# A change to a kernel

A Trainium2 kernel in raw Bass. Each change is traced through the code before it is run; then its result is given, and at the end why.

## The inputs

From the reference program:

~~~python
kernel_name = 'mk_gnn_ffn_d4_gnn_r32_3b1894'
~~~

The reference program's inputs, by name, type and shape:

~~~text
x: float32 [256, 768]
src: int32 [8192]
dst: int32 [8192]
edge_type_34: int32 [8192]
L0_gnn_W1: float32 [768, 6144]
L0_gnn_a_src1: float32 [8, 768]
L0_gnn_a_dst1: float32 [8, 768]
L0_gnn_b1: float32 [6144]
L0_gnn_W2: float32 [6144, 768]
L0_gnn_a_src2: float32 [1, 768]
L0_gnn_a_dst2: float32 [1, 768]
L0_gnn_b2: float32 [768]
L0_ffn_fc1_w: float32 [96, 768]
L0_ffn_fc1_b: float32 [96]
L0_ffn_fc2_w: float32 [768, 96]
L0_ffn_fc2_b: float32 [768]
L0_ffn_gate_pair: float32 [6, 2, 768]
L0_ffn_atom_in_w: float32 [5, 96, 768]
L0_ffn_atom_in_b: float32 [5, 96]
L0_ffn_atom_out_w: float32 [5, 768, 96]
L0_ffn_atom_out_b: float32 [5, 768]
L0_ffn_balance_bias: float32 [6, 2]
L1_gnn_W1: float32 [768, 6144]
L1_gnn_a_src1: float32 [8, 768]
L1_gnn_a_dst1: float32 [8, 768]
L1_gnn_b1: float32 [6144]
L1_gnn_W2: float32 [6144, 768]
L1_gnn_a_src2: float32 [1, 768]
L1_gnn_a_dst2: float32 [1, 768]
L1_gnn_b2: float32 [768]
L1_ffn_W1: float32 [512, 768]
L1_ffn_b1: float32 [512]
L1_ffn_W2: float32 [768, 512]
L1_ffn_b2: float32 [768]
L1_ffn_Wo: float32 [768, 768]
L1_ffn_bo: float32 [768]
L1_ffn_gamma: float32 [768]
L1_ffn_beta: float32 [768]
L2_gnn_W: float32 [768, 768]
L2_gnn_b: float32 [768]
L2_ffn_router_w: float32 [768, 8]
L2_ffn_router_b: float32 [8]
L2_ffn_w1: float32 [8, 768, 64]
L2_ffn_w2: float32 [8, 768, 64]
L2_ffn_w3: float32 [8, 64, 768]
L3_gnn_W_rel: float32 [34, 768, 768]
L3_gnn_W_root: float32 [768, 768]
L3_gnn_b_rgcn: float32 [768]
L3_gnn_W_gcn: float32 [768, 768]
L3_gnn_b_gcn: float32 [768]
L3_ffn_Wr: float32 [768, 8]
L3_ffn_br: float32 [8]
L3_ffn_W1: float32 [8, 768, 96]
L3_ffn_b1: float32 [8, 96]
L3_ffn_W2: float32 [8, 96, 768]
L3_ffn_b2: float32 [8, 768]
L3_ffn_ln_g: float32 [768]
L3_ffn_ln_b: float32 [768]
~~~

## The kernel

This version passes the check below. Parts that the changes do not touch are left out, as marked.

~~~python
from contextlib import ExitStack, contextmanager
import numpy as np
import concourse.bass as bass
from concourse import mybir
FP32 = mybir.dt.float32
BF16 = mybir.dt.bfloat16
FP32R = mybir.dt.float32r
INT32 = mybir.dt.int32
UINT32 = mybir.dt.uint32
ALU = mybir.AluOpType
ACT = mybir.ActivationFunctionType
AX = mybir.AxisListType
P = 128
N = 256
M = N // P
D = 768
K = D // P
# ... lines 18 to 22 left out
REL = 34
HALF = D // 2
# ... lines 25 to 30 left out
NCLS, ATOMS, FH = 6, 5, 96
INNER = 512
EXP2, HID2 = 8, 64
EXP3, HID3 = 8, 96
# ... lines 35 to 43 left out
        before = self.n
# ... lines 45 to 49 left out
def gnn_ffn_kernel(nc, t):
    ctx = ExitStack()
    with ctx:
# ... lines 53 to 59 left out
        x_sb = sb("x_sb", [P, M, D])
        xT_hi = sb("xT_hi", [P, K, N], FP32R)
        xT_lo = sb("xT_lo", [P, K, N], FP32R)
# ... lines 63 to 67 left out
        h_sb = z_b[:, :, :].rearrange("p (m a) n -> p m (a n)", m=M)
# ... lines 69 to 73 left out
        ge = spare[:, 0:M * EXP3 * (HID3 + 1)].rearrange("p (m e h) -> p m e h", m=M, e=EXP3)
        a_bc = sb("a_bc", [P, 2, D])
        gamma_bc, beta_bc = a_bc[:, 0, :], a_bc[:, 1, :]
# ... lines 77 to 116 left out
        stats = sb("stats", [P, M, 2, 6])
        mv = sb("mv", [P, M, 2])
        std = sb("std", [P, M])
        rstd = sb("rstd", [P, M])
# ... lines 121 to 128 left out
        rw_hi = sb("rw_hi", [P, K * 8], FP32R)
        rw_lo = sb("rw_lo", [P, K * 8], FP32R)
        rb = sb("rb", [P, 8])
        lg = sb("lg", [P, 16, M, 8])
# ... lines 133 to 149 left out
        bank = [ctx.enter_context(nc.psum_tensor(f"bank{i}", [P, 512], FP32)) for i in range(8)]
# ... lines 151 to 157 left out
        w_used = sem("w_used")
# ... lines 159 to 172 left out
        ln_var, ln_std, ln_xn, ln_t, ln_high, ln_low = [sem("ln_" + s) for s in ("var", "std", "xn", "t", "high", "low")]
# ... lines 174 to 178 left out
        sum_mm, att2_mm, out_ready = sem("sum_mm"), sem("att2_mm"), sem("out_ready")
        f_mm = [sem(f"ffn{s}_mm") for s in range(4)]
        f_act = [sem(f"ffn{s}_act") for s in range(4)]
        f_dve = [sem(f"ffn{s}_dve") for s in range(4)]
        atoms_kept, atoms_t = sem("atoms_kept"), sem("atoms_t")
        g_mm, g_kept, g_high, g_low, g_out = [sem("gcn_" + s) for s in ("mm", "kept", "high", "low", "out")]
        rw_high, rw_low = sem("rw_high"), sem("rw_low")
        r_count, r_mm, r_high, r_low, r_out, r_acc = [sem("rel_" + s) for s in ("count", "mm", "high", "low", "out", "acc")]
# ... lines 187 to 189 left out
        stored = sem("stored")
        C_GAT, C_FFN0, C_FFN1, C_GCN2, C_FFN2, C_ROOT, C_REL, C_GCN3, C_FFN3 = (0, 20), 18, 38, 41, 42, 45, 46, 81, 82
        def nth(c):
            return c - 1 if c < C_GAT[1] else c - 3
        NTH_GAT = (0, 18)
        def half_of(c):
            return (c + 1) % 2 if c in (C_FFN0, C_FFN0 + 1) else c % 2
        SHAPES = {C_FFN0: (P, (3, 3), (ATOMS + 1) * FH), C_FFN0 + 1: (FH + 1, (3, 3), D), C_FFN1: (P, (3, 3), INNER),
                  C_FFN1 + 1: (P, (3, 1), D), C_FFN2: (P, (3, 3), INNER), C_FFN2 + 1: (P, (3, 3), INNER),
                  C_FFN2 + 2: (P, (3, 1), D), C_FFN3 + 1: (HID3 + 1, (3, 3), D), C_FFN3 + 2: (HID3 + 1, (1, 1), D)}
        WHOLE = (P, (3, 3), D)
        def used(c):
            return c + 3
# ... lines 203 to 206 left out
        def flat(ap):
            return ap.rearrange("p a b -> p (a b)")
        NODE_BANKS = [[(3, 0, 512, 0), (5, 0, 256, 512)], [(6, 0, 512, 0), (7, 0, 256, 512)]]
        SUM_BANKS = [[(0, 0, 512, 0), (2, 0, 256, 512)], [(1, 0, 512, 0), (2, 256, 512, 512)]]
        TURNED = [((2, 3), (1, 4)), ((0, 1), (4, 2)), ((0, 1), (2, 4)), ((0, 1), (2, 4)), ((0, 1), (2, 4)), ((2, 4), (6, 7)),
                  ((0, 1), (4, 3)), ((4, 7), (1, 6)), ((2, 4), (6, 7))]
        AGG_BANKS = [[(3, 0, 512, 0), (5, 0, 256, 512)], [(0, 0, 512, 0), (1, 0, 256, 512)]]
        def turned_half(buf, m, half):
            return buf[:, 3 * half:3 * half + 3, m * P:(m + 1) * P]
        def turned_bank(i, m, half):
            return bank[TURNED[i][m][half]][:, 0:3 * P].rearrange("p (k n) -> p k n", k=3)
# ... lines 218 to 223 stand in the diff
        REL_T = [(hid_hi, hid_lo), (xT_hi, xT_lo)]
        block = ctx.enter_context(nc.Block())
        @block.sync
        def _(sp):
            sp.dma_start(x_sb[:, :, :], row_tiles(t["x"], P)).then_inc(ld_x, 16)
            for j, name in enumerate(("src", "dst", "edge_type_34")):
                sp.dma_start(edge_i[:, j, :], t[name]).then_inc(ld_edge, 16)
            def load(n, dram, shape=WHOLE):
                rows_, tiles, cols = shape
                even = rows_ - rows_ % 16
                for p in range(2):
                    part = row_tiles(dram, rows_)[:, p * tiles[0]:p * tiles[0] + tiles[p], :]
                    sp.wait_ge(w_high[p], n)
                    sp.wait_ge(w_low[p], n)
                    sp.dma_start(w_in[0:even, p, 0:tiles[p], 0:cols], part[0:even]).then_inc(w_full[p], 16)
                    if even < rows_:
                        sp.dma_start(w_in[even:rows_, p, 0:tiles[p], 0:cols], part[even:rows_]).then_inc(w_row[p], 16)
            def load_chunk(c, dram):
                load(nth(c), dram, SHAPES.get(c, WHOLE))
            def gat(layer):
                w1, w2, n0 = t[f"L{layer}_gnn_W1"], t[f"L{layer}_gnn_W2"], NTH_GAT[layer]
                load(n0 + 1, w1[:, 0:D])
                if layer == 0:
                    sp.wait_ge(zeroed, 1)
                    sp.dma_start(table.rearrange("(p t) n -> p t n", p=P),
                                 zrow[:, :].unsqueeze(1).to_broadcast([P, ROWS // P, N])).then_inc(cleared, 16)
                with sp.Fori(0, HEADS - 1) as h:
# ... lines 251 to 262 left out
            load_chunk(C_FFN2 + 1, t["L2_ffn_w2"])
            load_chunk(C_FFN2 + 2, t["L2_ffn_w3"])
            load_chunk(C_ROOT, t["L3_gnn_W_root"])
            with sp.Fori(0, REL) as r:
                load(r + nth(C_REL), t["L3_gnn_W_rel"][bass.ds(r * D, D), :])
            load_chunk(C_GCN3, t["L3_gnn_W_gcn"])
# ... lines 269 to 278 stand in the diff
            pool.memset(zrow[:, :], 0.0).then_inc(zeroed, 1)
            pool.memset(ones[:, :], 1.0).then_inc(consts, 1)
            pool.memset(zero[:, :], 0.0).then_inc(consts, 1)
            pool.memset(hat[:, :], 1.0).then_inc(w_used, 2)
            pool.memset(first[:, :], 0.0).then_inc(b_taken, 1)
# ... lines 284 to 331 left out
            for p in range(2):
# ... lines 333 to 338 left out
                if p == 0:
                    pool.wait_ge(e_added, 16 * ET + 16)
                    pool.wait_ge(r_count, REL - 1)
# ... lines 342 to 346 left out
        def _(pe):
            def mm(out, lhsT, rhs, start=True, stop=True, **kw):
                return pe.matmul(out, lhsT, rhs, start=start, stop=stop, **kw)
            def mm3(outs, lhsT, start, stop, **kw):
                for a in range(2):
                    for out, rhs in outs:
                        for b in range(2 - a):
                            last = mm(out, lhsT[a], rhs[b], start and a + b == 0, stop and a == 1, **kw)
                return last
            def part(hi, lo, *idx):
                return hi[idx], lo[idx]
# ... lines 358 to 360 left out
            def chunk(c):
                weights(nth(c))
# ... lines 363 to 366 left out
            def idle(b, n):
                for _ in range(n):
                    mm(bank[b][:, :], zero[:, 0:P], zero[:, :])
# ... lines 370 to 377 left out
            def of_tile(i, m):
                def ready(k):
                    if m == 0 and k % 3 == 0:
                        pe.wait_ge(ln_low, 4 * i + k // 3 + 1)
                    if m == 1 and k == 0:
                        pe.wait_ge(ln_low, 4 * i + 4)
                    if m == 0 and k == 4 and i > 0:
                        turn_tile(i, 1)
                return ready
            def of_both(i):
                def ready(k):
                    if k % 3 == 0:
                        pe.wait_ge(ln_low, 4 * i + 3 + k // 3)
                return ready
            def pair(mark, before, k):
                if k % 2 == 0:
                    pe.wait_ge(mark, before + k // 2 + 1)
            def nodes(m, banks, lhs, rhs, ready=lambda k: None):
                n = len(lhs)
                for k in range(n):
                    ready(k)
                    last = mm3([(bank[b][:, c0:c1], rhs(k, o, o + c1 - c0)) for (b, c0, c1, o) in banks[m]],
                               lhs[k], k == 0, k == n - 1)
                return last
            def node_tile(hi, lo, m, ks):
                return [(hi[:, k, m * P:(m + 1) * P], lo[:, k, m * P:(m + 1) * P]) for k in range(ks)]
            def of_w(half, rows_=P):
                return lambda k, c0, c1: (w_hi[0:rows_, half, k, c0:c1], w_lo[0:rows_, half, k, c0:c1])
# ... lines 406 to 421 left out
            def gat(layer, between=lambda: None):
                c0, n0, b0 = C_GAT[layer], NTH_GAT[layer], layer * HEADS
                def up(h, n, first=False):
                    for m, banks in ((0, (5, 6)), (1, (3, 4))):
# ... lines 426 to 437 left out
                        last.then_inc(*((h_mm, 1) if m == 0 else (w_used, 2 if first else 1)))
                def down(h, n, i0, i1):
# ... lines 440 to 448 left out
                    if i1 == M * K:
                        last.then_inc(w_used, 1)
                def down_last(h, n):
# ... lines 452 to 454 left out
                    for j in range(3):
# ... lines 456 to 458 left out
                        for m, (b, c0_, c1, o) in SUMMED:
# ... lines 460 to 465 left out
                            if b == 1:
                                last.then_inc(w_used, 2)
# ... lines 468 to 510 left out
            def count():
                pe.wait_ge(ln_low, 4)
# ... lines 513 to 534 left out
            for k in range(K):
                if k % 3 == 0:
                    pe.wait_ge(ln_low, 4 + k // 3 + 1)
                last = mm3([(bank[3][0:NCLS, 0:ATOMS * FH], of_w(1)(k, FH, (ATOMS + 1) * FH))],
                           part(xT_hi, xT_lo, slice(0, P), k, slice(0, NCLS)), k == 0, k == K - 1)
            last.then_inc(f_mm[0], 1)
# ... lines 541 to 544 left out
            last.then_inc(w_used, 1)
# ... lines 546 to 553 left out
            pe.wait_ge(f_dve[0], 3)
            mm(bank[5][0:FH + 1, 0:2 * NCLS], ones[0:NCLS, 0:FH + 1], flat(wdiag[:, :, :])).then_inc(f_mm[0], 1)
            idle(0, 19)
            pe.wait_ge(f_dve[0], 7)
            chunk(C_FFN0 + 1)
            hid0 = [part(hid_hi, hid_lo, slice(0, FH + 1), 0, slice(m * P, (m + 1) * P)) for m in range(M)]
            nodes(0, NODE_BANKS, [hid0[0]] + [(ZT[0][:, d * P:(d + 1) * P], ZT[1][:, d * P:(d + 1) * P]) for d in range(ATOMS)],
                  of_w(0, FH + 1)).then_inc(f_mm[0], 1)
            pe.wait_ge(e_cntT_low, 1)
            nodes(1, NODE_BANKS, [hid0[1]], of_w(0, FH + 1)).then_inc(w_used, 1)
# ... lines 564 to 578 left out
            chunk(C_FFN1)
            columns(INNER // P, 0, xT_hi, xT_lo, K, 3, (f_mm[1], w_used), of_both(3))
            chunk(C_FFN1 + 1)
            columns(K, 1, hid_hi, hid_lo, INNER // P, 5, (f_mm[1], f_mm[1], w_used), lambda k: pair(f_dve[1], 0, k))
            chunk(C_FFN1 + 2)
            nodes(0, NODE_BANKS, node_tile(xT_hi, xT_lo, 0, K), of_w(0), lambda k: pair(f_dve[1], 2, k)).then_inc(f_mm[1], 1)
            nodes(1, NODE_BANKS, node_tile(xT_hi, xT_lo, 1, K), of_w(0)).then_inc(w_used, 1)
            def gcn(s, half, c, i, n):
                turn_tile(i, 0, n)
                idle(TURNED[i][1][0], 2)
                chunk(c)
                nodes(0, NODE_BANKS, node_tile(xT_hi, xT_lo, 0, K), of_w(half), of_tile(i, 0)).then_inc(g_mm, 1)
                nodes(1, NODE_BANKS, node_tile(xT_hi, xT_lo, 1, K), of_w(half), of_tile(i, 1)).then_inc(w_used, 1)
                pe.wait_ge(e_cntT_low, 1)
                for sm in range(M):
                    idle(AGG_BANKS[1][0][0], 0 if sm else 2)
                    pe.wait_ge(g_low, 2 * s + sm + 1)
                    for m in range(M):
                        last = mm3([(bank[b][:, c0:c1], of_h(sm, o, o + c1 - c0)) for (b, c0, c1, o) in AGG_BANKS[m]],
                                   part(cntT_hi, cntT_lo, slice(0, P), sm, slice(m * P, (m + 1) * P)), sm == 0, sm == M - 1,
# ... lines 599 to 611 stand in the diff
            def gated(m, half, ready):
                for k in range(K):
                    ready(k)
                    last = mm3([(bank[((3, 5), (4, 7))[m][half]][:, :], of_w(half)(k, 0, INNER))],
# ... lines 616 to 624 stand in the diff
            pe.wait_ge(x_many, 1)
            mm(bank[1][:, 0:2], ones[:, :], many[:, 0:2]).then_inc(x_type, 1)
            for m in range(M):
                idle(2, 4 if m else 0)
                pe.wait_ge(f_dve[2], 2 + m)
                for j in range(2):
                    for k in (2 * j, 2 * j + 1):
                        last = pe.transpose(bank[3 + j][:, (k % 2) * N + m * P:(k % 2) * N + (m + 1) * P],
                                            flat(neg_b[:, 2 * m:2 * m + 2, :])[:, k * P:(k + 1) * P], ident[:, :])
                    if m == 1:
                        last.then_inc(f_mm[2], 1)
            chunk(C_FFN2 + 2)
            nodes(0, NODE_BANKS, node_tile(hid_hi, hid_lo, 0, INNER // P), of_w(0), lambda k: pair(f_dve[2], 3, k)).then_inc(f_mm[2], 1)
            nodes(1, NODE_BANKS, node_tile(hid_hi, hid_lo, 1, INNER // P), of_w(0)).then_inc(w_used, 1)
            pe.wait_ge(x_rows, 1)
            turn_tile(6, 0, 3)
            idle(4, 2)
            def product(m, lhs, half, ready=lambda k: None):
                for k in range(K):
                    ready(k)
                    last = mm3([(bank[b][:, c0:c1], of_w(half)(k, o, o + c1 - c0)) for (b, c0, c1, o) in REL_BANKS[m]],
# ... lines 646 to 648 left out
            product(0, node_tile(xT_hi, xT_lo, 0, K), 1, of_tile(6, 0)).then_inc(r_out, 1)
            product(1, node_tile(xT_hi, xT_lo, 1, K), 1, of_tile(6, 1)).then_inc(w_used, 1)
# ... lines 651 to 659 left out
            def excess():
                pe.wait_ge(r_count, REL + 1)
# ... lines 662 to 668 left out
            def relation(r, half, following):
                pe.wait_ge(r_low, r * 3 + 3)
                weights(r + nth(C_REL))
                pe.wait_ge(r_acc, r * 2 + 1)
                product(0, node_tile(*REL_T[half], 0, K), half).then_inc(r_out, 1)
                following()
                pe.wait_ge(r_acc, r * 2 + 2)
                product(1, node_tile(*REL_T[half], 1, K), half).then_inc(w_used, 1)
            pe.wait_ge(x_low, 1)
            mean(0, 0)
            idle(7, 7)
            with pe.Fori(0, REL // 2 - 1) as i:
                relation(i * 2, 0, lambda: mean(i * 2 + 1, 1))
                relation(i * 2 + 1, 1, lambda: mean(i * 2 + 2, 0))
            relation(REL - 2, 0, lambda: mean(REL - 1, 1))
            relation(REL - 1, 1, excess)
            pe.wait_ge(r_low, REL * 3 + 3)
            weights(REL + nth(C_REL))
            pe.wait_ge(r_acc, REL * 2 + 1)
            product(0, node_tile(*REL_T[0], 0, K), 0).then_inc(w_used, 1)
            gcn(1, 1, C_GCN3, 7, 2)
# ... lines 690 to 714 stand in the diff
            act.dma_start(b1c[:, 0, :], t["L0_gnn_b1"]).then_inc(ld_const, 16)
            act.dma_start(b1c[:, 1, :], t["L1_gnn_b1"]).then_inc(ld_const, 16)
            act.dma_start(bb[:, :], t["L0_ffn_balance_bias"]).then_inc(ld_const, 16)
            act.dma_start(sbias[0:FH, 0:ATOMS + 1], t["ffn0_bias"]).then_inc(ld_const, 16)
            act.dma_start(sbias[:, 6:10], t["L1_ffn_b1"]).then_inc(ld_const, 16)
            act.dma_start(sbias[:, 10:16], t["L1_ffn_b2"]).then_inc(ld_const, 16)
            def row_bc(out, dram, mark):
                act.dma_start(out, dram.partition_broadcast(P)).then_inc(mark, 16)
            def load_heads(layer, h):
                for j, a in enumerate(("a_src1", "a_dst1")):
                    row_bc(a_bc[:, j, :], t[f"L{layer}_gnn_{a}"][bass.ds(h, 1), :].rearrange("a n -> (a n)"), ld_a)
            def load_key(b):
                act.wait_ge(b_same, b)
                act.dma_start(flat(key_row[:, :, :]), key_rows[bass.ds(b, 1), :].rearrange("a n -> (a n)").partition_broadcast(P)).then_inc(ld_key, 16)
            def load_last(layer):
                for j, a in enumerate(("a_src2", "a_dst2")):
                    row_bc(a_bc[:, j, :], t[f"L{layer}_gnn_{a}"][0, :], ld_a)
            def keep(out, ps, mark, func=ACT.Copy, **kw):
                act.activation(out, ps, func, **kw).then_inc(mark, 1)
            odd_rows = [0, 0]
            def high(n, free, half, shape=WHOLE, parts=(0, 1), loaded=None):
                rows_, tiles, cols = shape
                act.wait_ge(w_used, free)
                for p in parts:
                    act.wait_ge(w_full[p], (n if loaded is None else loaded) * 16)
                    if rows_ % 16:
# ... lines 741 to 748 stand in the diff
                    deviations[0] += 1
                    act.wait_ge(ln_var, deviations[0])
                    keep(std[:, m:m + 1], mv[:, m, 1:2], ln_std, ACT.Sqrt, bias=LN_EPS)
            def evict_tile(i, m):
                for half in range(2):
                    act.wait_ge(ln_t, 4 * i + 2 * m + half + 1)
                    keep(turned_half(xT_hi, m, half), turned_bank(i, m, half), ln_high)
            def tile_by_tile(i):
                for m in range(M):
                    deviation(m)
                    evict_tile(i, m)
            def attend(u, ahead):
                act.wait_ge(masked, u + 1)
                for m in range(M):
                    keep(prob[:, m, :], leaky[:, m, :], exped, ACT.Exp, bias=small[:, m:m + 1])
                ahead()
                act.wait_ge(aT_mm, u + 1)
                keep(flat(aT_hi[:, :, :]), bank[7][:, :], aT_high)
            def gat(layer, after):
                c0, n0, b0 = C_GAT[layer], NTH_GAT[layer], layer * HEADS
                def head(h, ahead, first_head=False, last_head=False):
                    u = h + 9 * layer
                    for m, banks in ((0, (5, 6)), (1, (3, 4))):
                        if m == 0:
                            act.wait_ge(h_mm, h + (HEADS * layer + 1))
                        else:
                            act.wait_ge(w_used, h * 2 + used(c0))
# ... lines 776 to 782 left out
                    def kept(j):
                        act.wait_ge(att_mm, a + (j + 1))
                        for k in (2 * j, 2 * j + 1):
                            last = act.activation(z_b[:, k, :], bank[(5, 3, 4)[j]][:, (k % 2) * N:(k % 2 + 1) * N], ACT.Identity,
                                                  bias=b1_head[:, k:k + 1])
# ... lines 788 to 820 left out
                for i, (m, (b, c0_, c1, o)) in enumerate(SUMMED):
                    act.wait_ge(*((w_used, used(c0 + 17)) if b == 1 else (sum_mm, 2 * layer + max(i, 1))))
# ... lines 823 to 836 left out
            act.dma_start(flat(key_row[:, :, :]), key_rows[0, :].partition_broadcast(P)).then_inc(ld_key, 16)
# ... lines 838 to 844 left out
            act.wait_ge(f_mm[0], 1)
# ... lines 846 to 848 left out
            act.wait_ge(f_dve[0], 1)
            keep(gate[:, 8:11], gate[:, 0:3], f_act[0], ACT.Sqrt)
            act.wait_ge(f_dve[0], 2)
            keep(gate[:, 24:25], gate[:, 22:23], f_act[0], ACT.Tanh, scale=0.5)
            act.wait_ge(w_used, used(C_FFN0))
            keep(hrow[0:FH, :], bank[4][0:FH, 0:N], f_act[0], ACT.Gelu, bias=sbias[0:FH, 0:1])
            act.wait_ge(atoms_t, 1)
            for a in range(ATOMS):
                keep(hat[0:FH, a * NCLS:(a + 1) * NCLS], bank[2][0:FH, a * NCLS:(a + 1) * NCLS], f_act[0], ACT.Gelu,
                     bias=sbias[0:FH, a + 1:a + 2])
            act.wait_ge(f_dve[0], 4)
            keep(hid_hi[0:FH + 1, 0, :], hrow, f_act[0])
            act.wait_ge(f_dve[0], 6)
# ... lines 862 to 872 left out
            for c in range(INNER // P):
                act.wait_ge(*((f_mm[1], 1) if c < 2 else (w_used, used(C_FFN1))))
                for out in (z_b, hid_hi):
                    keep(out[:, c, :], bank[3 + c // 2][:, (c % 2) * N:(c % 2 + 1) * N], f_act[1], ACT.Relu,
                         bias=sbias[:, 6 + c:7 + c])
            high_chunk(C_FFN1 + 2)
            for c in range(K):
                act.wait_ge(*((f_mm[1], 2 + c // 2) if c < 4 else (w_used, used(C_FFN1 + 1))))
                for out in (neg_b, xT_hi):
                    keep(out[:, c, :], bank[5 + c // 2][:, (c % 2) * N:(c % 2 + 1) * N], f_act[1], ACT.Identity,
                         bias=sbias[:, 10 + c:11 + c])
            high_chunk(C_GCN2)
            def gcn(s, c):
                act.wait_ge(e_dinv, 1)
                for m in range(M):
                    act.wait_ge(*((g_mm, s + 1) if m == 0 else (w_used, used(c))))
# ... lines 889 to 904 left out
            act.wait_ge(f_dve[2], 1)
            keep(lg[:, 2, :, :], lg[:, 1, :, :], f_act[2], ACT.Exp)
            act.wait_ge(w_used, used(C_FFN2))
# ... lines 908 to 910 left out
            for j in range(2):
                act.wait_ge(f_mm[2], 3 + j)
# ... lines 913 to 920 left out
            for m in range(M):
                act.wait_ge(*((f_mm[2], 5) if m == 0 else (w_used, used(C_FFN2 + 2))))
# ... lines 923 to 930 left out
            def round_means(r, half, more):
# ... lines 932 to 935 left out
                for j in range(3):
                    act.wait_ge(r_mm, r * 3 + (j + 1))
                    keep(flat(REL_T[half][0][:, 2 * j:2 * j + 2, :]), bank[3 + j][:, :], r_high)
            with act.Fori(0, REL // 2 - 1) as i:
                for half in range(2):
                    round_means(i * 2 + half, half, True)
            for r in (REL - 2, REL - 1):
                round_means(r, r % 2, False)
            for p in range(2):
                act.wait_ge(w_gathered[p], 48)
                high(REL + nth(C_REL), REL + used(C_REL - 2), 0, parts=(p,), loaded=REL + nth(C_REL) - 1)
            for j in range(3):
                act.wait_ge(r_mm, REL * 3 + (j + 1))
                keep(REL_T[0][0][:, 2 * j:2 * j + 2, 0:P], bank[3 + j][:, 0:N].rearrange("p (k n) -> p k n", k=2), r_high)
            high_chunk(C_GCN3)
            evict_tile(7, 0)
            evict_tile(7, 1)
            act.dma_start(rw[:, :].rearrange("p (k e) -> p k e", k=K), row_tiles(t["L3_ffn_Wr"], P)).then_inc(ld_mid, 16)
            row_bc(rb[:, :], t["L3_ffn_br"], ld_mid)
            row_bc(hbias_bc[:, :], t["L3_ffn_b1"], ld_mid)
            row_bc(gamma_bc[:, :], t["L3_ffn_ln_g"], ld_mid)
            row_bc(beta_bc[:, :], t["L3_ffn_ln_b"], ld_mid)
            high_chunk(C_FFN3)
# ... lines 959 to 974 stand in the diff
            step = Steps(dve, dve_step)
            add_, mul, mx = ALU.add, ALU.mult, ALU.max
            def tt(out, a, b, op):
                return dve.tensor_tensor(out, a, b, op)
            def ts(out, a, s1, op0, s2=None, op1=None):
                return dve.tensor_scalar(out, a, s1, s2, op0, op1) if op1 is not None else dve.tensor_scalar(out, a, s1, None, op0)
            def dot(out, a, b, acc, op0=mul, op1=add_):
                return dve.tensor_tensor_reduce(out=out, in0=a, in1=b, scale=1.0, scalar=0.0, op0=op0, op1=op1, accum_out=acc)
            def low_of(out, whole, high_, mark):
                tt(out, whole, high_.bitcast(FP32), ALU.subtract).then_inc(mark, 1)
            def low(n, half, shape=WHOLE, parts=(0, 1)):
                rows_, tiles, cols = shape
                for p in parts:
                    dve.wait_ge(w_high[p], n + 1)
                    low_of(w_lo[0:rows_, half, 3 * p:3 * p + tiles[p], 0:cols], w_in[0:rows_, p, 0:tiles[p], 0:cols],
                           w_hi[0:rows_, half, 3 * p:3 * p + tiles[p], 0:cols], w_low[p])
            def low_chunk(c, parts=(0, 1)):
                low(nth(c), half_of(c), SHAPES.get(c, WHOLE), parts)
            moments_taken = [0]
            def moments(buf, m):
                for j in range(2):
                    last = dve.bn_stats(stats[:, m, j, :], buf[:, m, j * HALF:(j + 1) * HALF])
                step(last)
                dve.bn_aggr(mv[:, m, :], flat(stats[:, m, :, :])).then_inc(ln_var, 1)
                moments_taken[0] += 1
                dve.wait_ge(ln_std, moments_taken[0])
                step(dve.reciprocal(rstd[:, m:m + 1], std[:, m:m + 1]))
            def stats_of(m):
                for j in range(2):
                    last = dve.bn_stats(stats[:, m, j, :], x_sb[:, m, j * HALF:(j + 1) * HALF])
                step(last)
                dve.bn_aggr(mv[:, m, :], flat(stats[:, m, :, :])).then_inc(ln_var, 1)
                moments_taken[0] += 1
            def scaled(m, before=0):
                dve.wait_ge(ln_std, moments_taken[0] - before)
                step(dve.reciprocal(rstd[:, m:m + 1], std[:, m:m + 1]))
                ts(xn[:, m, :], x_sb[:, m, :], mv[:, m, 0:1], ALU.subtract, rstd[:, m:m + 1], mul).then_inc(ln_xn, 1)
            def low_tile(i, m):
                for half in range(2):
                    dve.wait_ge(ln_high, 4 * i + 2 * m + half + 1)
                    low_of(turned_half(xT_lo, m, half), turned_bank(i, m, half), turned_half(xT_hi, m, half), ln_low)
            def biased(bias):
                dve.wait_ge(ld_bias, 16 * (bias + 1))
# ... lines 1018 to 1024 stand in the diff
                scaled(0)
                stats_of(1)
# ... lines 1027 to 1032 stand in the diff
            def scores(u, layer, ahead, together=False):
                dve.wait_ge(ld_a, u * 32 + 32)
                def h_parts(m):
                    dve.wait_ge(h_high, u * 4 + (m + 3 if together else 2 * m + 2))
                    low_of(h_lo[:, m, :], h_sb[:, m, :], h_hi[:, m, :], h_low)
                for j, m in ((0, 0), (1, 0), (0, 1), (1, 1)):
                    dve.wait_ge(h_kept, u * 4 + (m + 3 if together else 2 * m + 2))
                    last = dot(junk[:, :], h_sb[:, m, :], a_bc[:, j, :], scal[:, 2 * j + m:2 * j + m + 1])
# ... lines 1041 to 1047 left out
                for m in range(M):
                    last = dve.scalar_tensor_tensor(score[:, m, :], bank[7][:, 0:N], scal[:, 2 + m:3 + m], mask[:, m, :], add_, add_)
                step(last)
                step(dve.scalar_tensor_tensor(flat(leaky[:, :, :]), flat(score[:, :, :]), 0.2, flat(score[:, :, :]), mul, mx))
# ... lines 1052 to 1077 left out
            def gat(layer):
                c0, n0 = C_GAT[layer], NTH_GAT[layer]
                step(ts(flat(mask[:, :, :]), flat(cnt[:, layer, :, :]), 0.0, ALU.is_equal, NONE, mul))
                def head(h, first_head=False, last_head=False):
# ... lines 1082 to 1086 left out
                    def negative(j):
                        dve.wait_ge(z_kept, a + (j + 1))
                        ts(flat(neg_b[:, 2 * j:2 * j + 2, :]), flat(z_b[:, 2 * j:2 * j + 2, :]), 0.0, ALU.min).then_inc(z_neg, 1)
                    def unit(j):
                        dve.wait_ge(z_exp, a + (j + 1))
                        dve.scalar_tensor_tensor(flat(neg_b[:, 2 * j:2 * j + 2, :]), flat(neg_b[:, 2 * j:2 * j + 2, :]), -1.0,
                                                 flat(z_b[:, 2 * j:2 * j + 2, :]), add_, mx).then_inc(elu, 1)
# ... lines 1094 to 1122 left out
                def stream(m):
# ... lines 1124 to 1143 left out
            dve.scalar_tensor_tensor(key[:, :], key[:, :], float(N), edge_f[:, 1, :], mul, add_).then_inc(key_made, 1)
# ... lines 1145 to 1176 left out
            dve.tensor_reduce(deg[:, :], cnt[:, 0, :, :], AX.X, add_).then_inc(e_deg, 1)
# ... lines 1178 to 1184 left out
            last.then_inc(f_dve[0], 1)
            dve.wait_ge(f_act[0], 1)
# ... lines 1187 to 1191 left out
            tt(gate[:, 22:23], gate[:, 20:21], gate[:, 21:22], ALU.subtract).then_inc(f_dve[0], 1)
            step(tt(gate[:, 30:31], gate[:, 20:21], gate[:, 21:22], ALU.is_ge))
            ts(gate[:, 31:32], gate[:, 30:31], -1.0, mul, 1.0, add_)
            dve.wait_ge(f_act[0], 2)
# ... lines 1196 to 1201 left out
            last.then_inc(f_dve[0], 1)
            step(dve.memset(hrow[FH:FH + 1, :], 1.0))
            low_chunk(C_FFN0 + 1, parts=(1,))
            dve.wait_ge(f_act[0], 3)
            dve.memset(hrow[:, 0:NCLS], 0.0).then_inc(f_dve[0], 1)
            dve.wait_ge(e_std, 1)
            dve.reciprocal(dinv[:, :], sd[:, :]).then_inc(e_dinv, 1)
            dve.wait_ge(f_act[0], 4 + ATOMS)
            low_of(hid_lo[0:FH + 1, 0, :], hrow, hid_hi[0:FH + 1, 0, :], f_dve[0])
            dve.wait_ge(f_mm[0], 2)
# ... lines 1212 to 1216 left out
            last.then_inc(f_dve[0], 1)
            dve.wait_ge(f_act[0], 5 + ATOMS)
# ... lines 1219 to 1222 left out
            def ffn0_out(m):
                dve.wait_ge(*((f_mm[0], 3) if m == 0 else (w_used, used(C_FFN0 + 1))))
# ... lines 1225 to 1231 left out
            def affine_out(m, bias):
                for (b, c0, c1, o) in NODE_BANKS[m]:
                    if bias:
                        last = tt(h_sb[:, m, o:o + c1 - c0], bank[b][:, c0:c1], hbias_bc[:, o:o + c1 - c0], add_)
                    else:
                        last = dve.tensor_copy(h_sb[:, m, o:o + c1 - c0], bank[b][:, c0:c1])
                step(last)
                moments(h_sb, m)
                step(dve.scalar_tensor_tensor(h_sb[:, m, :], h_sb[:, m, :], mv[:, m, 0:1], gamma_bc[:, :], ALU.subtract, mul))
                return dve.scalar_tensor_tensor(x_sb[:, m, :], h_sb[:, m, :], rstd[:, m:m + 1], x_sb[:, m, :], mul, add_)
            low_chunk(C_FFN1 + 1, parts=(1,))
            for j in range(2):
                dve.wait_ge(f_act[1], 4 * j + 4)
# ... lines 1245 to 1254 left out
            for m in range(M):
                last = dot(rtmp[:, m, :], rsel[:, m, :], iota[:, 0:REL], many[:, 2 + m:3 + m])
            step(last)
            step(tt(many[:, 2:3], many[:, 2:3], many[:, 3:4], add_))
            ts(many[:, 0:1], many[:, 2:3], float(D), mul)
            ts(many[:, 1:2], many[:, 2:3], float(N), mul).then_inc(x_many, 1)
            for j in range(3):
                dve.wait_ge(f_act[1], 8 + 4 * j + 4)
                low_of(xT_lo[:, 2 * j:2 * j + 2, :], neg_b[:, 2 * j:2 * j + 2, :], xT_hi[:, 2 * j:2 * j + 2, :], f_dve[1])
            low_chunk(C_GCN2)
            for m in range(M):
                dve.wait_ge(*((f_mm[1], 4) if m == 0 else (w_used, used(C_FFN1 + 2))))
                step(affine_out(m, True))
                stats_of(m)
                scaled(m)
                low_tile(4, m)
            biased(2)
            def gcn_low(s):
                for m in range(M):
                    dve.wait_ge(g_kept, 4 * s + 2 * m + 2)
                    dve.wait_ge(g_high, 4 * s + 2 * m + 2)
# ... lines 1276 to 1289 stand in the diff
            gcn_out(0)
            def bc(ap):
                return ap.to_broadcast([P, M, 8])
            i8 = iota8[:, :].unsqueeze(1).to_broadcast([P, M, 8])
            def first_max(p, o):
                step(dve.tensor_reduce(lg[:, o, :, 0], lg[:, p, :, :], AX.X, mx))
                step(tt(lg[:, o + 1, :, :], lg[:, p, :, :], bc(lg[:, o, :, 0:1]), ALU.is_equal))
                step(tt(lg[:, o + 1, :, :], lg[:, o + 1, :, :], i8, mul))
                step(dve.tensor_reduce(lg[:, o + 2, :, 0], lg[:, o + 1, :, :], AX.X, ALU.min))
                step(tt(lg[:, o + 3, :, :], i8, bc(lg[:, o + 2, :, 0:1]), ALU.is_equal))
            def route(s):
                dve.wait_ge(f_mm[s], s - 1)
                step(tt(lg[:, 0, :, :], bank[0][:, 0:M * 8].rearrange("p (m e) -> p m e", m=M),
                        rb[:, :].unsqueeze(1).to_broadcast([P, M, 8]), add_))
                step(dve.tensor_reduce(lg[:, 15, :, 0], lg[:, 0, :, :], AX.X, mx))
                tt(lg[:, 1, :, :], lg[:, 0, :, :], bc(lg[:, 15, :, 0:1]), ALU.subtract).then_inc(f_dve[s], 1)
                dve.wait_ge(f_act[s], 1)
                step(dve.tensor_reduce(lg[:, 15, :, 1], lg[:, 2, :, :], AX.X, add_))
                step(dve.reciprocal(lg[:, 15, :, 2], lg[:, 15, :, 1]))
                step(tt(lg[:, 3, :, :], lg[:, 2, :, :], bc(lg[:, 15, :, 2:3]), mul))
            low_chunk(C_FFN2 + 1)
# ... lines 1311 to 1313 left out
            for m, b in enumerate((5, 7)):
                dve.wait_ge(f_act[2], 2 + m)
                dve.wait_ge(*((f_mm[2], 2) if m == 0 else (w_used, used(C_FFN2 + 1))))
# ... lines 1317 to 1319 left out
                tt(hm, hm, lg[:, 7, m, :].unsqueeze(2).to_broadcast([P, EXP2, HID2]), mul).then_inc(f_dve[2], 1)
            for j in range(2):
                dve.wait_ge(f_act[2], 4 + j)
                low_of(flat(hid_lo[:, 2 * j:2 * j + 2, :]), bank[3 + j][:, :], flat(hid_hi[:, 2 * j:2 * j + 2, :]), f_dve[2])
            low_chunk(C_ROOT)
            def counts(half, landed):
                dve.wait_ge(ld_ct[half], landed)
                ts(flat(REL_C[half][:, :, :]), flat(ct[:, half, :, :]), EXACT, ALU.min).then_inc(r_count, 1)
# ... lines 1328 to 1332 left out
            tt(xrow_f[:, K:K + M], widx[:, 0:M], rstar[:, 1:2].to_broadcast([P, M]), add_).then_inc(x_rows, 1)
            def gated_out(m):
                dve.wait_ge(f_act[2], 7 + 2 * m)
# ... lines 1336 to 1346 left out
            def excess(landed):
                dve.wait_ge(ld_excess, landed)
                step(ts(flat(prob[:, :, :]), flat(ct[:, 0, :, :]), -EXACT, add_, 0.0, mx))
                tt(REL_C[0][:, :, 0:P], prob[:, :, 0:P], prob[:, :, P:N], add_).then_inc(r_count, 1)
            def summed(u, m):
                dve.wait_ge(*((r_out, u + 1) if m == 0 else (w_used, u + used(C_ROOT))))
# ... lines 1353 to 1380 left out
            with dve.Fori(1, REL // 2) as i:
                for half in range(2):
# ... lines 1383 to 1386 left out
                    low(r + nth(C_REL), half)
# ... lines 1388 to 1390 left out
            dve.wait_ge(r_acc, REL * 2 - 1)
            accumulate(REL - 2, 1)
            low(nth(C_REL) + REL, 0)
            accumulate(REL - 1, 0)
            for j in range(3):
                dve.wait_ge(r_high, REL * 3 + (j + 1))
                low_of(REL_T[0][1][:, 2 * j:2 * j + 2, 0:P], bank[3 + j][:, 0:N].rearrange("p (k n) -> p k n", k=2),
                       REL_T[0][0][:, 2 * j:2 * j + 2, 0:P], r_low)
            accumulate(REL - 1, 1)
            low_chunk(C_GCN3)
            dve.wait_ge(r_acc, REL * 2 + 2)
            dve.wait_ge(w_used, used(C_REL + REL))
            for m in range(M):
                weighted(m, REL_BANKS[0], xinv[:, m:m + 1]).then_inc(ln_xn, 1)
            low_tile(7, 0)
# ... lines 1406 to 1413 stand in the diff
            first_max(8, 9)
            step(tt(lg[:, 13, :, 0], lg[:, 4, :, 0], lg[:, 9, :, 0], add_))
            step(dve.reciprocal(lg[:, 13, :, 1], lg[:, 13, :, 0]))
            step(tt(lg[:, 7, :, :], lg[:, 7, :, :], bc(lg[:, 4, :, 0:1]), mul))
            step(tt(lg[:, 12, :, :], lg[:, 12, :, :], bc(lg[:, 9, :, 0:1]), mul))
            step(tt(lg[:, 14, :, :], lg[:, 7, :, :], lg[:, 12, :, :], add_))
            step(tt(lg[:, 14, :, :], lg[:, 14, :, :], bc(lg[:, 13, :, 1:2]), mul))
            dve.wait_ge(ld_mid, LD_MID[3])
            for m in range(M):
# ... lines 1423 to 1444 stand in the diff
    a = {name: np.asarray(v) for name, v in inputs.items()}
    arrays = {}
    def put(name, v):
        arrays[name] = np.ascontiguousarray(v)
    plain = ["x", "L0_gnn_W1", "L0_gnn_W2", "L0_gnn_a_src1", "L0_gnn_a_dst1", "L0_gnn_a_src2", "L0_gnn_a_dst2",
# ... lines 1450 to 1483 left out
~~~

## The check

Each version is built for the chip and then run in the instruction-level simulator with its race detector on. The run must end, and the outputs must be finite and agree with the reference within bounds. A version can fail by a data race, a semaphore race, a deadlock, NaN or inf, wrong values, a read of memory that it has not written, or a refusal by the build. The simulator fills memory that was never written with NaN and refuses most reads of bytes that still belong to an earlier tile.

## Change 1, to the kernel above

~~~diff
--- before.py
+++ after.py
@@ -218,6 +218,7 @@
         SUMMED = [(0, SUM_BANKS[0][1]), (1, SUM_BANKS[1][1]), (0, SUM_BANKS[0][0]), (1, SUM_BANKS[1][0])]
         HT3 = [[flat(ap[0:HID3 + 1, 2 * j:2 * j + 2, :]) for ap in (hid_hi, hid_lo)] for j in range(3)] + \
               [[ap[0:HID3 + 1, 0, 0:512] for ap in (h_hi, h_lo)]]
+        HT3_BANKS = (4, 1, 2, 0)
         ZT = [flat(ap[0:FH + 1, 2:6, :])[:, 0:ATOMS * P] for ap in (hid_hi, hid_lo)]
         REL_C = [aT_hi, aT_lo]
         REL_BANKS = [[(0, 0, 512, 0), (2, 0, 256, 512)], [(1, 0, 512, 0), (6, 0, 256, 512)]]
@@ -269,10 +270,12 @@
             load_chunk(C_FFN3, t["L3_ffn_W1"])
             load_chunk(C_FFN3 + 1, t["ffn3_out"][0:K * (HID3 + 1), :])
             load_chunk(C_FFN3 + 2, t["ffn3_out"][K * (HID3 + 1):, :])
-            for m in range(M):
-                sp.wait_ge(out_ready, m + 1)
-                sp.dma_start(t["out"][m * P:(m + 1) * P, :], x_sb[:, m, :]).then_inc(stored, 16)
-            sp.wait_ge(stored, 16 * M)
+            sp.wait_ge(out_ready, 1)
+            sp.dma_start(t["out"][0:P, :], x_sb[:, 0, :]).then_inc(stored, 16)
+            for j in range(2):
+                sp.wait_ge(out_ready, j + 2)
+                sp.dma_start(t["out"][P:N, j * HALF:(j + 1) * HALF], x_sb[:, 1, j * HALF:(j + 1) * HALF]).then_inc(stored, 16)
+            sp.wait_ge(stored, 16 * 3)
         @block.gpsimd
         def _(pool):
             step = Steps(pool, pool_step)
@@ -599,13 +602,20 @@
                                    skip_group_check=True)
                         if sm == M - 1:
                             last.then_inc(g_out, 1)
-            def router(s):
-                pe.wait_ge(rw_low, s - 1)
-                for m in range(M):
-                    for k in range(K):
-                        last = mm3([(bank[0][:, m * 8:(m + 1) * 8], part(rw_hi, rw_lo, slice(0, P), slice(k * 8, (k + 1) * 8)))],
-                                   part(xT_hi, xT_lo, slice(0, P), k, slice(m * P, (m + 1) * P)), k == 0, k == K - 1)
-                last.then_inc(f_mm[s], 1)
+            def with_router(s, m, ready):
+                def route_step(k):
+                    return mm3([(bank[0][:, m * 8:(m + 1) * 8], part(rw_hi, rw_lo, slice(0, P), slice(k * 8, (k + 1) * 8)))],
+                               part(xT_hi, xT_lo, slice(0, P), k, slice(m * P, (m + 1) * P)), k == 0, k == K - 1)
+                def both(k):
+                    ready(k)
+                    if m == 0:
+                        route_step(k)
+                    elif k < 3:
+                        route_step(2 * k)
+                        last = route_step(2 * k + 1)
+                        if k == 2:
+                            last.then_inc(f_mm[s], 1)
+                return both
             gcn(0, 1, C_GCN2, 4, 3)
             turn_tile(5, 0, 8)
             idle(6, 2)
@@ -616,9 +626,9 @@
                                part(xT_hi, xT_lo, slice(0, P), k, slice(m * P, (m + 1) * P)), k == 0, k == K - 1)
                 return last
             chunk(C_FFN2)
-            gated(0, 0, of_tile(5, 0))
-            gated(1, 0, of_tile(5, 1)).then_inc(w_used, 1)
-            router(2)
+            pe.wait_ge(rw_low, 1)
+            gated(0, 0, with_router(2, 0, of_tile(5, 0)))
+            gated(1, 0, with_router(2, 1, of_tile(5, 1))).then_inc(w_used, 1)
             chunk(C_FFN2 + 1)
             gated(0, 1, lambda k: None).then_inc(f_mm[2], 1)
             gated(1, 1, lambda k: None).then_inc(w_used, 1)
@@ -690,25 +700,30 @@
             turn_tile(8, 0, 8)
             idle(6, 2)
             chunk(C_FFN3)
-            nodes(0, NODE_BANKS, node_tile(xT_hi, xT_lo, 0, K), of_w(0), of_tile(8, 0)).then_inc(f_mm[3], 1)
-            pe.wait_ge(ln_low, 4 * 8 + 4)
-            router(3)
-            nodes(1, NODE_BANKS, node_tile(xT_hi, xT_lo, 1, K), of_w(0)).then_inc(w_used, 1)
-            idle(4, 14)
-            pe.wait_ge(f_dve[3], 3)
-            for j in range(4):
-                for e in (2 * j, 2 * j + 1):
-                    for m in range(M):
-                        last = pe.transpose(bank[3 + j][0:HID3 + 1, (e % 2) * N + m * P:(e % 2) * N + (m + 1) * P],
+            pe.wait_ge(rw_low, 2)
+            nodes(0, NODE_BANKS, node_tile(xT_hi, xT_lo, 0, K), of_w(0), with_router(3, 0, of_tile(8, 0))).then_inc(f_mm[3], 1)
+            nodes(1, NODE_BANKS, node_tile(xT_hi, xT_lo, 1, K), of_w(0), with_router(3, 1, of_tile(8, 1))).then_inc(w_used, 1)
+            idle(4, 8)
+            for m in range(M):
+                pe.wait_ge(f_dve[3], 4 + m)
+                for j in range(4):
+                    for e in (2 * j, 2 * j + 1):
+                        last = pe.transpose(bank[HT3_BANKS[j]][0:HID3 + 1, (e % 2) * N + m * P:(e % 2) * N + (m + 1) * P],
                                             ge[:, m, e, :], ident[:, :])
-                last.then_inc(f_mm[3], 1)
-            pe.wait_ge(f_dve[3], 7)
+                    if m == 1:
+                        last.then_inc(f_mm[3], 1)
             chunk(C_FFN3 + 1)
-            chunk(C_FFN3 + 2)
-            for m in range(M):
-                last = nodes(m, NODE_BANKS, [[ap[:, (e % 2) * N + m * P:(e % 2) * N + (m + 1) * P] for ap in HT3[e // 2]] for e in range(EXP3)],
-                             lambda e, a, b: of_w(1 - e // K, HID3 + 1)(e if e < K else (e - K) * 3, a, b))
-                last.then_inc(w_used, 1)
+            def hidden(m):
+                return [[ap[:, (e % 2) * N + m * P:(e % 2) * N + (m + 1) * P] for ap in HT3[e // 2]] for e in range(EXP3)]
+            def w_out(e, a, b):
+                return of_w(1 - e // K, HID3 + 1)(e if e < K else (e - K) * 3, a, b)
+            def hidden_low(e):
+                pair(f_dve[3], 5, e)
+                if e == K:
+                    chunk(C_FFN3 + 2)
+            nodes(0, NODE_BANKS, hidden(0), w_out, hidden_low).then_inc(w_used, 1)
+            for j, mark in enumerate((f_mm[3], w_used)):
+                nodes(0, [[(6 + j, 0, HALF, j * HALF)]], hidden(1), w_out).then_inc(mark, 1)
         @block.scalar
         def _(act):
             act.dma_start(bias_bc[:, :], t["L0_gnn_b2"].partition_broadcast(P)).then_inc(ld_bias, 16)
@@ -741,8 +756,8 @@
                         odd_rows[p] += 16
                         act.wait_ge(w_row[p], odd_rows[p])
                     keep(w_hi[0:rows_, half, 3 * p:3 * p + tiles[p], 0:cols], w_in[0:rows_, p, 0:tiles[p], 0:cols], w_high[p])
-            def high_chunk(c):
-                high(nth(c), used(c - 2), half_of(c), SHAPES.get(c, WHOLE), loaded=nth(c) - (1 if c > C_REL + REL else 0))
+            def high_chunk(c, parts=(0, 1)):
+                high(nth(c), used(c - 2), half_of(c), SHAPES.get(c, WHOLE), parts, nth(c) - (1 if c > C_REL + REL else 0))
             deviations = [0]
             def deviation(*tiles):
                 for m in tiles:
@@ -959,16 +974,21 @@
             gcn(1, C_GCN3)
             act.wait_ge(ld_mid, LD_MID[3])
             keep(rw_hi[:, :], rw[:, :], rw_high)
-            tile_by_tile(8)
-            high_chunk(C_FFN3 + 1)
+            deviation(0)
+            evict_tile(8, 0)
+            deviation(1)
+            high_chunk(C_FFN3 + 1, parts=(0,))
+            evict_tile(8, 1)
+            high_chunk(C_FFN3 + 1, parts=(1,))
             act.wait_ge(f_dve[3], 1)
             keep(lg[:, 2, :, :], lg[:, 1, :, :], f_act[3], ACT.Exp)
-            act.wait_ge(f_dve[3], 2)
-            keep(h_sb[:, :, :], h_sb[:, :, :], f_act[3], ACT.Gelu_apprx_tanh)
+            for m in range(M):
+                act.wait_ge(f_dve[3], 2 + m)
+                keep(h_sb[:, m, :], h_sb[:, m, :], f_act[3], ACT.Gelu_apprx_tanh)
             high_chunk(C_FFN3 + 2)
             for j in range(4):
                 act.wait_ge(f_mm[3], 3 + j)
-                keep(HT3[j][0], bank[3 + j][0:HID3 + 1, :], f_act[3])
+                keep(HT3[j][0], bank[HT3_BANKS[j]][0:HID3 + 1, :], f_act[3])
             deviation(0, 1)
         @block.vector
         def _(dve):
@@ -1018,7 +1038,7 @@
                 for m in range(M):
                     last = tt(x_sb[:, m, :], x_sb[:, m, :], bias_bc[:, :], add_)
                 step(last)
-            def boundary(i, stream, bias=None, after_first=lambda: None):
+            def boundary(i, stream, bias=None, after_first=lambda: None, before_last=lambda: None):
                 step(stream(0))
                 stats_of(0)
                 step(stream(1))
@@ -1027,6 +1047,7 @@
                 low_tile(i, 0)
                 after_first()
                 scaled(1)
+                before_last()
                 low_tile(i, 1)
                 if bias is not None:
                     biased(bias)
@@ -1276,14 +1297,14 @@
                     low_of(h_lo[:, m, :], h_sb[:, m, :], h_hi[:, m, :], g_low)
                 dve.wait_ge(rw_high, s + 1)
                 low_of(rw_lo[:, :], rw[:, :], rw_hi[:, :], rw_low)
-            def gcn_out(s):
+            def gcn_out(s, before_last=lambda: None):
                 def stream(m):
                     dve.wait_ge(g_out, 2 * s + m + 1)
                     for (b, c0, c1, o) in AGG_BANKS[m]:
                         xs = x_sb[:, m, o:o + c1 - c0]
                         last = dve.scalar_tensor_tensor(xs, bank[b][:, c0:c1], dinv[:, m:m + 1], xs, mul, add_)
                     return last
-                boundary(5 + 3 * s, stream)
+                boundary(5 + 3 * s, stream, before_last=before_last)
             dve.wait_ge(e_dinv, 1)
             low_chunk(C_FFN2)
             gcn_low(0)
@@ -1406,8 +1427,8 @@
             low_tile(7, 1)
             low_chunk(C_FFN3)
             gcn_low(1)
-            gcn_out(1)
-            low_chunk(C_FFN3 + 1)
+            gcn_out(1, lambda: low_chunk(C_FFN3 + 1, parts=(0,)))
+            low_chunk(C_FFN3 + 1, parts=(1,))
             route(3)
             first_max(3, 4)
             step(dve.scalar_tensor_tensor(lg[:, 8, :, :], lg[:, 7, :, :], -2.0, lg[:, 3, :, :], mul, add_))
@@ -1423,22 +1444,37 @@
                 dve.wait_ge(*((f_mm[3], 1) if m == 0 else (w_used, used(C_FFN3))))
                 for (b, c0, c1, o) in NODE_BANKS[m]:
                     last = tt(h_sb[:, m, o:o + c1 - c0], bank[b][:, c0:c1], hbias_bc[:, o:o + c1 - c0], add_)
-            last.then_inc(f_dve[3], 1)
-            dve.wait_ge(f_act[3], 2)
+                last.then_inc(f_dve[3], 1)
             for m in range(M):
+                dve.wait_ge(f_act[3], 2 + m)
                 dve.tensor_copy(ge[:, m, :, HID3], lg[:, 14, m, :])
-                last = tt(ge[:, m, :, 0:HID3], h_sb[:, m, :].rearrange("p (e h) -> p e h", e=EXP3),
-                          lg[:, 14, m, :].unsqueeze(2).to_broadcast([P, EXP3, HID3]), mul)
-            last.then_inc(f_dve[3], 1)
+                tt(ge[:, m, :, 0:HID3], h_sb[:, m, :].rearrange("p (e h) -> p e h", e=EXP3),
+                   lg[:, 14, m, :].unsqueeze(2).to_broadcast([P, EXP3, HID3]), mul).then_inc(f_dve[3], 1)
+            for j in range(4):
+                dve.wait_ge(f_act[3], 4 + j)
+                low_of(HT3[j][1], bank[HT3_BANKS[j]][0:HID3 + 1, :], HT3[j][0], f_dve[3])
             low_chunk(C_FFN3 + 2)
-            for j in range(4):
-                dve.wait_ge(f_act[3], 3 + j)
-                low_of(HT3[j][1], bank[3 + j][0:HID3 + 1, :], HT3[j][0], f_dve[3])
             plus_beta()
-            for m in range(M):
-                dve.wait_ge(w_used, used(C_FFN3 + 1 + m))
-                affine_out(m, False).then_inc(out_ready, 1)
-                dve.wait_ge(out_ready, m + 1)
+            dve.wait_ge(w_used, used(C_FFN3 + 1))
+            affine_out(0, False).then_inc(out_ready, 1)
+            dve.wait_ge(out_ready, 1)
+            halves = [slice(j * HALF, (j + 1) * HALF) for j in range(2)]
+            for j in range(2):
+                dve.wait_ge(*((f_mm[3], 7) if j == 0 else (w_used, used(C_FFN3 + 2))))
+                last = dve.bn_stats(stats[:, 1, j, :], bank[6 + j][:, 0:HALF])
+            step(last)
+            dve.bn_aggr(mv[:, 1, :], flat(stats[:, 1, :, :])).then_inc(ln_var, 1)
+            moments_taken[0] += 1
+            dve.wait_ge(ln_var, moments_taken[0])
+            for j in range(2):
+                last = dve.scalar_tensor_tensor(h_sb[:, 1, halves[j]], bank[6 + j][:, 0:HALF], mv[:, 1, 0:1], gamma_bc[:, halves[j]],
+                                                ALU.subtract, mul)
+            step(last)
+            dve.wait_ge(ln_std, moments_taken[0])
+            step(dve.reciprocal(rstd[:, 1:2], std[:, 1:2]))
+            for j in range(2):
+                dve.scalar_tensor_tensor(x_sb[:, 1, halves[j]], h_sb[:, 1, halves[j]], rstd[:, 1:2], x_sb[:, 1, halves[j]],
+                                         mul, add_).then_inc(out_ready, 1)
 def kernel(**inputs):
     import concourse.bacc as bacc
     from concourse.bass_utils import run_bass_kernel_spmd
~~~

### Trace

1. The hunks in order.
 - `HT3_BANKS = (4, 1, 2, 0)` is new and names PSUM banks for the hidden transposes.
 - SP: three stores instead of two. They use `out_ready` at 1, 2, 3, and `stored` up to 48.
 - PE: `router` becomes `with_router`, interleaved into `gated` and `nodes` (bank 0, `rw_low`, `f_mm[2]`, `f_mm[3]`).
 - PE tail: transposes are ordered by tile into banks 4, 1, 2, 0. The output product for tile 0 goes to banks 3 and 5, and tile 1 goes to banks 6 and 7 in halves of 384.
 - ACT: `high_chunk` takes `parts`. The C_FFN3+1 conversion is split around `evict_tile(8, 1)`, Gelu runs per tile, and evictions read the new banks.
 - DVE: `before_last` is added in `boundary` and `gcn_out`. `f_dve[3]` increments per tile, `low_of` moves ahead of `low_chunk(C_FFN3 + 2)`, and the last layer norm of tile 1 is open-coded on PSUM.

2. `HT3_BANKS`: does any earlier reader still hold banks 4, 1, 2 or 0 when the transposes write? Banks 2 and 4 held turned tile (8,0), `TURNED[8] = ((2, 4), (6, 7))`. The second tile's `ready(0)` waits `ln_low` 36, after both tile-0 reads. Bank 1 was read by the DVE `stream(1)` of the aggregate, ahead of `low_tile(8, 0)`. Bank 0 is read by `route(3)` before `f_dve[3]` reaches 1, and the transposes wait for 4. `idle(4, 8)` is on the same queue as the transposes, and the skill page on TensorE says matmuls complete in program order. Closed.

3. SP stores. DVE increments `out_ready` once for tile 0 and once per half of tile 1: 1, 2, 3. SP waits 1, then `j + 2` = 2 and 3. The DRAM columns are 0:384 and 384:768 of rows 128:256, and the final wait is 48 = 3·16, the full total, so no partial fill can satisfy it. The store of `x_sb[:, 0, :]` overlaps DVE writes to `x_sb[:, 1, ...]` only, which are other bytes.

4. `with_router`, bank 0. The m = 0 trip does `ready(k)` and then `route_step(k)`, k = 0..5, with start at 0 and stop at 5. Could bank 0 still be under DVE's read of `AGG_BANKS[1]`? `ready(0)` waits `ln_low` 4i+1, and `boundary` runs `step(stream(1))` before `low_tile(i, 0)`. It is closed for i = 5 and i = 8.
 For m = 1, k = 0, 1, 2 yields steps 0,1; 2,3; 4,5, after `ready(0)` waits 4i+4, so all six xT slices of tile 1 are ready. The m = 1 start clears bits in bank 0 only after the m = 0 group ended, and the surrounding accumulations are in banks 3, 5, 4, 6, 7. `turn_tile(i, 1)` at k = 4 writes 6 and 7. The open groups therefore never share a bank.

5. Router marks. In layer 2, `f_mm[2]` becomes 1 at k = 2 of `gated(1, 0)` and `route(2)` waits 1; the next increment, by `gated(0, 1)`, comes later. In layer 3, `nodes(0)` gives 1 and the router 2; `route(3)` waits `s - 1` = 2. `rw_low` 1 and 2 come from `gcn_low(0)` and `gcn_low(1)`, which run before `gcn_out`, so the PE wait needs nothing from the later PE work. While DVE reads bank 0, PE writes elsewhere: in layer 3 it writes 6, 7, then 4, and bank 0 only after `f_dve[3]` 4.

6. Counts in layer 3.
 - `f_dve[3]`: route 1, bias adds 2 and 3, `ge` 4 and 5, `low_of` 6, 7, 8, 9.
 - ACT waits 1, then `2 + m` = 2, 3. PE waits `4 + m` = 4, 5. `pair(f_dve[3], 5, e)` waits 6 at e = 0, 7 at 2, 8 at 4 and 9 at 6.
 - `f_act[3]`: Exp 1, Gelu 2, 3, evictions 4..7. DVE waits 1, `2 + m`, then `4 + j`.
 - `f_mm[3]`: 1, 2, transposes 3..6 (only when m == 1), first half 7. ACT waits `3 + j`; DVE waits 7.
 All agree. At each transpose increment both tiles of bank `HT3_BANKS[j]` are written, so all 512 columns on 97 partitions are defined.

7. Weight chunks. Numbers: nth(82) = 79, nth(83) = 80, nth(84) = 81. Can the split conversion deadlock? ACT part 0 waits `w_used` ≥ used(81) = 84, met by the tile-1 product of `gcn(1, ...)`. Its data need SP's `load(80)`, which waits for chunk 79's high and low; `high_chunk(C_FFN3)` and `low_chunk(C_FFN3)` precede. DVE's `before_last` waits `w_high[0]` ≥ 81, which ACT gives after `deviation(1)`. That needs `ln_var` from `stats_of(1)`, issued before DVE stops there. ACT then goes to `evict_tile(8, 1)`, whose PE transpose needs `ln_xn` from `scaled(1)`, issued before `before_last()`. No cycle.
 `odd_rows[p]` is counted per part, so the split changes nothing. The positional call `parts, nth(c) - ...` fits `high(n, free, half, shape, parts, loaded)`.

8. Chunk 84. ACT converts after Gelu, with `w_used` ≥ used(82) = 85. DVE converts the low part after the four HT3 lows. PE meets `chunk(C_FFN3 + 2)` at e = 6, after waiting 9. ACT's HT3 evictions come after its conversion, and that conversion needs only SP and chunk 83's lows, finished before `route(3)`. No engine waits on a later step of itself.
 `of_w(1 - e // K)` selects half 1 for e = 0..5 and half 0 for 6 and 7 at tiles 0 and 3, matching `half_of(83)` = 1, `half_of(84)` = 0 and the (1, 1) shape.

9. Output banks. Tile 0 goes to 3 and 5, last read by DVE bias adds before `f_dve[3]` 2. Tile 1 goes to 6 and 7, last read before 3. PE has waited 9. `w_used`: 85 after FFN3, 86 for tile 0, 87 after the second half; DVE waits used(83) = 86 and used(84) = 87. PE filling bank 7 while DVE reads bank 6 is legal, since the skill page on PSUM places collisions on one bank and quadrant. The rhs spans 384 columns, inside one bank.

10. The open-coded norm. `bn_stats` reads 384 fp32 of PSUM, which VectorE may read. `scalar_tensor_tensor` has one PSUM tensor input and the SBUF gamma, so the limit of one PSUM input is kept. Is `mv[:, 1, :]` read stale by the next DVE instruction? `dve.wait_ge(ln_var, moments_taken[0])` waits for `bn_aggr` itself, both counters rising together. ACT's `deviation(0, 1)` waits the same count and writes `std[:, 1]`; DVE waits `ln_std` before the reciprocal. `step(last)` guards the h_sb halves, and `step(...)` guards `rstd`. The formula (y − mean)·gamma·rstd + x equals `affine_out`.

11. Per-tile Gelu: could ACT overwrite `h_sb[:, 0, :]` while DVE writes it? ACT waits 2, raised by the last tile-0 add; DVE's tile-1 add writes other bytes. `ge` for each tile waits that tile's Gelu. The ones-column copy precedes the marked multiply on the strict FIFO DVE queue, and PE waits for that mark.

12. `plus_beta` and `turn_tile` have their bodies left out, but their place in each order is preserved relative to their producers and consumers. Nothing printed fails. The riskiest new access is bank 0, written by the interleaved router under the aggregate's reader; `step(stream(1))` ahead of `ln_low` 4i+1 closes it. The forecast is a pass.

Verdict before the run: it passes the check (chance of passing: 88 in 100).

### Result

The version passed the check. It also gave the right result on a Trainium2 chip.

## Why change 1 passed

A near version failed with a data race:

~~~text
PsumBankConflict: PSUM bank conflict (core 0): PE WRITE(bank5) and the earlier Activation READ(bank5) both use PSUM bank 5, partitions 0-31, and nothing orders them: the earlier instruction is Activation instruction #888 and engine PE is only synchronized with Activation instructions through #886.
Prior Instruction I-4193 : ACT Activation wait:S[ffn3_mm]>=5 out=[dt.float32r@hid_hi_set+1024:[[1536, 97], [1, 512]]] in=[dt.float32@bank5_set:[[512, 97], [1, 512]], 0, 1, 0] func=ActivationFunctionType.Copy  update:S[ffn3_act]++1
[cut]
~~~

From that version to this one:

~~~diff
--- before.py
+++ after.py
@@ -219,4 +219,5 @@
         HT3 = [[flat(ap[0:HID3 + 1, 2 * j:2 * j + 2, :]) for ap in (hid_hi, hid_lo)] for j in range(3)] + \
               [[ap[0:HID3 + 1, 0, 0:512] for ap in (h_hi, h_lo)]]
+        HT3_BANKS = (4, 1, 2, 0)
         ZT = [flat(ap[0:FH + 1, 2:6, :])[:, 0:ATOMS * P] for ap in (hid_hi, hid_lo)]
         REL_C = [aT_hi, aT_lo]
@@ -708,5 +709,5 @@
                 for j in range(4):
                     for e in (2 * j, 2 * j + 1):
-                        last = pe.transpose(bank[3 + j][0:HID3 + 1, (e % 2) * N + m * P:(e % 2) * N + (m + 1) * P],
+                        last = pe.transpose(bank[HT3_BANKS[j]][0:HID3 + 1, (e % 2) * N + m * P:(e % 2) * N + (m + 1) * P],
                                             ge[:, m, e, :], ident[:, :])
                     if m == 1:
@@ -988,5 +989,5 @@
             for j in range(4):
                 act.wait_ge(f_mm[3], 3 + j)
-                keep(HT3[j][0], bank[3 + j][0:HID3 + 1, :], f_act[3])
+                keep(HT3[j][0], bank[HT3_BANKS[j]][0:HID3 + 1, :], f_act[3])
             deviation(0, 1)
         @block.vector
@@ -1452,5 +1453,5 @@
             for j in range(4):
                 dve.wait_ge(f_act[3], 4 + j)
-                low_of(HT3[j][1], bank[3 + j][0:HID3 + 1, :], HT3[j][0], f_dve[3])
+                low_of(HT3[j][1], bank[HT3_BANKS[j]][0:HID3 + 1, :], HT3[j][0], f_dve[3])
             low_chunk(C_FFN3 + 2)
             plus_beta()
@@ -1464,10 +1465,11 @@
             step(last)
             dve.bn_aggr(mv[:, 1, :], flat(stats[:, 1, :, :])).then_inc(ln_var, 1)
+            moments_taken[0] += 1
+            dve.wait_ge(ln_var, moments_taken[0])
             for j in range(2):
                 last = dve.scalar_tensor_tensor(h_sb[:, 1, halves[j]], bank[6 + j][:, 0:HALF], mv[:, 1, 0:1], gamma_bc[:, halves[j]],
                                                 ALU.subtract, mul)
-            moments_taken[0] += 1
+            step(last)
             dve.wait_ge(ln_std, moments_taken[0])
-            step(last)
             step(dve.reciprocal(rstd[:, 1:2], std[:, 1:2]))
             for j in range(2):
~~~

The easiest place to break was the start of the tile-0 output product. It writes banks 3 and 5 through `NODE_BANKS[0]`, and at e = 0 `pair(f_dve[3], 5, e)` waits only for 6. That mark follows the first `low_of`, which follows the first eviction. The other hidden banks may then still be under ACT or DVE reads. `HT3_BANKS = (4, 1, 2, 0)` keeps all four hidden banks apart from the output banks 3, 5, 6 and 7, so the early start is harmless.

The near version used `bank[3 + j]`. Its message names an ACT Copy of bank 5 that waits `ffn3_mm` ≥ 5, which is j = 2, as #888. PE is synchronized through #886, two instructions earlier, which fits the j = 0 eviction. The PE instruction is cut, but after the transposes that this Copy waits for, the printed PE code writes bank 5 only in the tile-0 output product. The rule is in the message and on the Trainium skill's PSUM page: two engines on one bank and quadrant must be ordered. Banks 3 and 5 are now last read by the bias adds, whose tile-0 mark is 2, and PE has already waited for 5.

The trace in hindsight. The forecast was right. Step 9 decided it ("last read by DVE bias adds"), together with step 2. Step 12 ranked bank 0 as riskiest instead of the partial wait before banks 3 and 5.

Step 8, "needs only SP and chunk 83's lows", is false: the conversion also waits `w_used` ≥ 85, as that step says itself; `nodes(1, ...)` supplies it earlier. Step 9, "PE has waited 9", holds only for the tile-1 product: the tile-0 product starts on banks 3 and 5 after 6, which is still past the mark 2 that it needs. Step 11, "ones-column copy", is false: the column copies `lg[:, 14, m, :]`, the gate.

Step 11 relied on queue order for that unmarked copy, and step 12 on the left-out bodies of `plus_beta` and `turn_tile`. The simulator run settles these for the checker; the chip run gave the right result once.

To carry over. When one wait for a whole set of evictions becomes a staged wait, check that the banks written after the first stage are not among the banks that later stages still read.
